# A change to a kernel

A Trainium2 kernel in raw Bass. Each change is traced through the code before it is run; then its result is given, and at the end why.

## The inputs

From the reference program:

~~~python
kernel_name = 'mk_seq_postln_d1_jaxref_r4_9dc92a'
_drawn_inputs = setup_inputs
def setup_inputs(seed: int=0):
    np.random.seed(seed)
    _w = jnp.asarray
    def _L0_attn_setup():
        import jax, jax.numpy as jnp
        import numpy as np
        D_MODEL = 256
        D_STATE = 64
        EXPAND = 2
        D_INNER = D_MODEL * EXPAND
        DT_RANK = 32
        B, L = (4, 1024)
        key = jax.random.key(seed)
        ks = jax.random.split(key, 8)
        s = lambda fan_in: 1.0 / np.sqrt(fan_in)
        return {'x': jax.random.normal(ks[0], (B, L, D_MODEL), dtype=jnp.float32), 'W_in': jax.random.uniform(ks[1], (2 * D_INNER, D_MODEL), minval=-s(D_MODEL), maxval=s(D_MODEL)), 'conv_w': jax.random.uniform(ks[2], (D_INNER, 1, 4), minval=-s(4), maxval=s(4)), 'conv_b': jax.random.uniform(ks[3], (D_INNER,), minval=-s(4), maxval=s(4)), 'W_x': jax.random.uniform(ks[4], (DT_RANK + 2 * D_STATE, D_INNER), minval=-s(D_INNER), maxval=s(D_INNER)), 'W_dt': jax.random.uniform(ks[5], (D_INNER, DT_RANK), minval=-s(DT_RANK), maxval=s(DT_RANK)), 'b_dt': jax.random.uniform(ks[6], (D_INNER,), minval=-s(DT_RANK), maxval=s(DT_RANK)), 'W_out': jax.random.uniform(ks[7], (D_MODEL, D_INNER), minval=-s(D_INNER), maxval=s(D_INNER))}
    _L0_attn_in = _L0_attn_setup()
    def _L0_ffn_setup():
        import jax, jax.numpy as jnp
        import numpy as np
        E = 16
        K = 4
        NG = 4
        TG = 2
        SCALE = 2.5
        NORM_TOPK = True
        H = 256
        I = 128
        SH_I = I * 2
        B, S = (2, 512)
        key = jax.random.key(seed)
        ks = jax.random.split(key, 9)
        def w(k, shape, fan_in):
            return jax.random.normal(k, shape, jnp.float32) * (1.0 / np.sqrt(fan_in))
        return {'hidden_states': jax.random.normal(ks[0], (B, S, H), jnp.float32), 'gate_w': w(ks[1], (E, H), H), 'gate_bias': jnp.zeros((E,), jnp.float32), 'Wg': w(ks[2], (E, I, H), H), 'Wu': w(ks[3], (E, I, H), H), 'Wd': w(ks[4], (E, H, I), I), 'Ws_g': w(ks[5], (SH_I, H), H), 'Ws_u': w(ks[6], (SH_I, H), H), 'Ws_d': w(ks[7], (H, SH_I), SH_I)}
    _L0_ffn_in = _L0_ffn_setup()
    _d = {'L0_attn_x': _L0_attn_in['x'], 'L0_attn_W_in': _L0_attn_in['W_in'], 'L0_attn_conv_w': _L0_attn_in['conv_w'], 'L0_attn_conv_b': _L0_attn_in['conv_b'], 'L0_attn_W_x': _L0_attn_in['W_x'], 'L0_attn_W_dt': _L0_attn_in['W_dt'], 'L0_attn_b_dt': _L0_attn_in['b_dt'], 'L0_attn_W_out': _L0_attn_in['W_out'], 'L0_ffn_gate_w': _L0_ffn_in['gate_w'], 'L0_ffn_gate_bias': _L0_ffn_in['gate_bias'], 'L0_ffn_Wg': _L0_ffn_in['Wg'], 'L0_ffn_Wu': _L0_ffn_in['Wu'], 'L0_ffn_Wd': _L0_ffn_in['Wd'], 'L0_ffn_Ws_g': _L0_ffn_in['Ws_g'], 'L0_ffn_Ws_u': _L0_ffn_in['Ws_u'], 'L0_ffn_Ws_d': _L0_ffn_in['Ws_d']}
    _x0 = _d['L0_attn_x']
    _d['L0_attn_x'] = jax.random.normal(jax.random.fold_in(jax.random.key(seed), 1), (2, 2048, 256), dtype=_x0.dtype)
    del _x0
    return _d
def setup_inputs(seed=0):
    import zlib
    import numpy as np
    out = dict(_drawn_inputs(seed))
    spreads = {'L0_ffn_gate_bias': (0.0, 0.1)}
    factors = {'L0_attn_W_x': 6.592, 'L0_attn_W_dt': 6.322, 'L0_attn_b_dt': 5.03}
    for name, (base, spread) in spreads.items():
        noise = np.random.default_rng([zlib.crc32(name.encode()), seed]).standard_normal(out[name].shape)
        drawn = base * np.exp(spread * noise) if base else spread * noise
        out[name] = jnp.asarray(drawn.astype(out[name].dtype))
    for name, factor in factors.items():
        out[name] = (out[name] * factor).astype(out[name].dtype)
    return out
~~~

## The kernel

This version passes the check below. Parts that the changes do not touch are left out, as marked.

~~~python
import concourse.bass as bass
from concourse import mybir
from contextlib import ExitStack
P = 128
F32 = mybir.dt.float32
F32R = mybir.dt.float32r
BF16 = mybir.dt.bfloat16
I32 = mybir.dt.int32
ALU = mybir.AluOpType
ACT = mybir.ActivationFunctionType
AX_X = mybir.AxisListType.X
EPS = 1e-5
# ... lines 13 to 18 left out
def mamba_moe(nc, x_tok, x_T, w_in_T, conv_w, conv_b, w_x_T, w_dt_T, b_dt, w_out_T,
              gate_w_T, gate_bias, wg_T, wu_T, wd_T, ws_g_T, ws_u_T, ws_d_T, out, seq_len):
    N, D = x_tok.shape
    DI = w_in_T.shape[1] // 2
    R = w_dt_T.shape[0]
    TAPS = conv_w.shape[2]
    E, _, I = wg_T.shape
# ... lines 26 to 29 left out
    KD, KI, KS = D // P, DI // P, SH // P
    NG = 4
# ... lines 32 to 50 left out
    with ExitStack() as ctx:
# ... lines 52 to 55 left out
        psum = ctx.enter_context(nc.psum_tensor("psum", [P, 8, T], F32))
        res = sb("res", [P, N // P, D])
        ident = sb("ident", [P, P])
# ... lines 59 to 77 left out
        segs = slice(LEAD, LEAD + NSEG)
# ... lines 79 to 93 left out
        win_hi, win_lo = (p1sb(n, [P, KD, 2 * DI], F32R) for n in ("win_hi", "win_lo"))
# ... lines 95 to 99 left out
        wdt = p1sb("wdt", [KDT, DI], F32R)
# ... lines 101 to 111 left out
        cw_taps = p1sb("cw_taps", [P, KI, TAPS])
        cbias = p1sb("cbias", [P, KI])
# ... lines 114 to 119 left out
        tri = p1sb("tri", [P, P], BF16)
        ones = p1sb("ones", [P, P], BF16)
        before = p1sb("before", [P, NG, NG])
# ... lines 123 to 151 left out
        p2sb = lambda name, shape, dt=F32: sb(name, shape, dt, p2)
        ew_gu_lo = p2sb("ew_gu_lo", [P, E, KD, 2 * I], F32R)
        ew_d_lo = p2sb("ew_d_lo", [P, E, D], F32R)
        tiles_in = p2sb("tiles_in", [P, RING, SUB, ROW])
        ew_gu_hi = p2sb("ew_gu_hi", [P, E, KD, 2 * I], F32R)
        g_act = p2sb("g_act", [P, SUB, I])
        IDS = 2 * RING
        y_ids = p2sb("y_ids", [P, IDS, SUB], I32)
        y_w = p2sb("y_w", [P, IDS, SUB])
        t_hi, t_lo = ([p2sb(f"{n}{i}", [P, KD, T], F32R) for i in range(2)] for n in ("t_hi", "t_lo"))
        e_act = p2sb("e_act", [P, SUB, I])
        a_hi, a_lo = p2sb("a_hi", [P, T], F32R), p2sb("a_lo", [P, T], F32R)
        y_out = [p2sb(f"y_out{i}", [P, SUB, D]) for i in range(2)]
        y_in = [p2sb(f"y_in{i}", [P, TOP, D]) for i in range(SUB)]
        y_out += y_in[0:2]
        y_out += [tiles_in[:, b, :, 0:D] for b in range(2)]
        ew_d_hi = p2sb("ew_d_hi", [P, E, D], F32R)
        p2.close()
        p3 = ctx.enter_context(ExitStack())
        LATE_IN = SUB * HT // 2
        y_in += [sb(f"y_in{SUB + i}", [P, TOP, D], F32, p3) for i in range(LATE_IN)]
        sb("between", [P, E * D + RING * SUB * ROW], F32, p3)
        y_in += [sb(f"y_in{SUB + i}", [P, TOP, D], F32, p3) for i in range(LATE_IN, 2 * LATE_IN)]
        assert LATE_IN * TOP * D <= E * KD * 2 * I
# ... lines 176 to 184 stand in the diff
            wout_mm ln_in bn bn_mv norm_step norm_ready x1_done xt_mm x1T_h x1T_l
            logit_mm logit_out gate_mm gate_sum gate_exp route_step sel_done rank_mm routed sent0 sent1 sent2
            sgu_mm ssilu h_done sd_mm res_done
            raw_in0 raw_in1 table_step table_mm table_done pad_at_done pad_ready pads_out w_high w_low w_stored gu_hi_in d_hi_in
            tile_in0 tile_in1 tile_in2 tile_in3 t_mm t_h t_l gu_mm g_silu e_mul at_mm a_h a_l y_mm
            y_evac y_id_done y_sent0_0 y_sent1_0 y_sent2_0 y_sent3_0 y_sent0_1 y_sent1_1 y_sent4_1 y_sent5_1
            y_in0 y_in1 y_in2 y_in3 y_in4 y_in5 y_in6 y_in7 y_in8 y_in9 y_in10 y_in11 y_in12 y_in13 y_in14 y_in15
            y_in16 y_in17 y_in18 y_in19 y_paired y_total
            y_used0 y_used1 y_used2 y_used3 y_paired_dve y_summed last_step cut_done
            o_bn o_agg o_norm o_ready o_done o_done_dve stored""".split()
        s = {n: sem(n) for n in names}
        def at_least_alone(eng, name, n):
            if isinstance(n, int):
                return at_least(eng, name, n)
            n = eng.to_reg(n)
            eng.wait_ge(s["ones_ready"], 1)
            eng.wait_ge(s[name], n)
        def at_least(eng, name, n):
            if isinstance(n, int) and n <= 0:
                return
            eng.wait_ge(s[name], n)
        TABLE_STEPS = (10, 35)
        def table_bank(h, i):
# ... lines 208 to 273 left out
        GU_PIECES, PIECES = E * GU_COLS // WCOLS, (E * GU_COLS + E * D_COLS) // WCOLS
        def piece(i, gu, d):
            if i < GU_PIECES:
                n = WCOLS // GU_COLS
                return gu[:, i * n:(i + 1) * n, :, :].rearrange("p e k i -> p (e k i)")
            n, i = WCOLS // D_COLS, i - GU_PIECES
            return d[:, i * n:(i + 1) * n, :].rearrange("p e d -> p (e d)")
        RAW_FIRST = E // 2
        PIECES_OF = [(0, 1, 2, 3), (4, 5, 6, 7), (8,), (9,), (10,), (11,)] + [()] * (NT - 6)
        assert sum(map(len, PIECES_OF)) == PIECES
        def up_bank(q):
            return 0 if q <= DEEP or (q - DEEP) % 2 == 0 else 2
        def x_turned(q, k):
            if q >= DEEP + 2:
                return psum[:, 5, :]
            return psum[:, 2 if k == 0 else 1 if q == 0 else 5, :]
        TABLE_TILE = HT + 2
        GU_FREE, D_FREE = (5, 13), 8
        LATE_GATE, LATE_RANKS, LATE_SENDS, LATE_TABLE = 0, 3, 3, 6
        DEEP = 5
        PADS_AT = (9, 10, 11, 11)
        HALO_STEPS = 5
        PAIRS = KI // 2
        def x_bank(c):
# ... lines 298 to 309 stand in the diff
        def _(sp_):
            def load_x(t):
                at_least(sp_, "x_hi_done", t)
                at_least(sp_, "x_lo_done", t)
                sp_.dma_start(xT[:, :, :], x_T.rearrange("(k p) n -> p k n", p=P)[:, :, bass.ds(t * T, T)]) \
                   .then_inc(s["xT_in"], 16)
            def load_tok(t):
                at_least(sp_, "x1_done", SUB * t)
                sp_.dma_start(xtok[:, :, :], x_tok.rearrange("(n p) d -> p n d", p=P)[:, bass.ds(t * SUB, SUB), :]) \
# ... lines 319 to 328 stand in the diff
                sp_.dma_start(wx[:, :, i * R:(i + 1) * R],
                              w_x_T.rearrange("(k p) n -> p k n", p=P)[:, :, 0:R]).then_inc(s["w_x_in"], 16)
            with nc.allow_non_contiguous_dma(reason="one row of 512 biases, once"):
                for i in range(2):
                    sp_.dma_start(wdt_f[3 * R + i:3 * R + i + 1, :].rearrange("o (c p) -> o c p", p=P),
                                  b_dt.rearrange("p c -> c p").unsqueeze(0)).then_inc(s["w_dt_in"], 16)
            load_x(1)
            sp_.dma_start(gw[:, :, :], gate_w_T.rearrange("(k p) n -> p k n", p=P)).then_inc(s["gate_in"], 16)
            for i, w in enumerate((ws_g_T, ws_u_T)):
                sp_.dma_start(wsgu_f[:, :, i * SH:(i + 1) * SH],
                              w.rearrange("(k p) n -> p k n", p=P)).then_inc(s["w_sgu_in"], 16)
            sp_.dma_start(wout[:, :, :], w_out_T.rearrange("(k p) n -> p k n", p=P)).then_inc(s["w_out_in"], 16)
            load_tok(0)
            sp_.dma_start(gbias[:, :], gate_bias.to_broadcast([P, E])).then_inc(s["bias_in"], 16)
            sp_.dma_start(wsd[:, :, :], ws_d_T.rearrange("(k p) n -> p k n", p=P)).then_inc(s["w_sd_in"], 16)
            for e in range(E):
                for i, w in enumerate((wg_T, wu_T)):
                    sp_.dma_start(raw_gu[:, e, :, i * I:(i + 1) * I],
                                  w[e, :, :].rearrange("(k p) i -> p k i", p=P)) \
                       .then_inc(s["raw_in0" if e < RAW_FIRST else "raw_in1"], 16)
            for e in range(0, E, SUB):
                sp_.dma_start(raw_d[:, e:e + SUB, :], wd_T[e:e + SUB, :, :].rearrange("e p d -> p e d")) \
                   .then_inc(s["raw_in1"], 16)
            def keep_high(i):
# ... lines 353 to 408 left out
            def load_tiles(j, u):
# ... lines 410 to 418 left out
                for i, first in enumerate(table_values(sp_, tile_at, q, IDLE)):
# ... lines 420 to 425 left out
                if q == RING - 1:
                    load_weights_down()
                for g in range(EQ):
                    if PADS_AT[g] == q:
                        at_least(sp_, "pad_at_done", 1)
                        pads(g)
            each_quad(load_tiles)
            def load_late(blocks):
                for b in blocks:
                    load_results(b // SUB, b % SUB, late_slot(b), 1)
            for g, i in block_beside(NQ - 1):
                load_results(g, i, i, g + 1)
            results_sent(sp_, 1, BQ)
            at_least(sp_, "gu_mm", NQ)
            load_late(MOST_BLOCKS)
            for first, end in zip((0, *CUTS), (*CUTS, SUB)):
                results_sent(sp_, 1, quads_done((NT - 1) * T + end * P))
                load_late(LAST_BLOCKS[first:end])
            for b, name, n in ((ACT_NORMED - SUB, "o_done", ACT_NORMED - 2), (ACT_NORMED, "o_done_dve", 2),
                               (ACT_NORMED + 2, "o_done_dve", 4)):
                at_least(sp_, name, n)
                sp_.dma_start(out.rearrange("(n p) d -> p n d", p=P)[:, b:b + 2, :],
                              res[:, b:b + 2, :]).then_inc(s["stored"], 16)
# ... lines 449 to 465 stand in the diff
            nc.gpsimd.iota(tok_row[:, :], pattern=[[TOP * (P - 1), SUB]], base=-1, channel_multiplier=TOP,
                           allow_small_or_imprecise_dtypes=True).then_inc(s["const_ready"], 1)
            nc.gpsimd.iota(counts[:, 0, :], pattern=[[CAP, E]], base=0, channel_multiplier=0,
                           allow_small_or_imprecise_dtypes=True).then_inc(s["const_ready"], 1)
            nc.gpsimd.iota(tile_no[:, :], pattern=[[0, 1]], base=0, channel_multiplier=1,
                           allow_small_or_imprecise_dtypes=True).then_inc(s["const_ready"], 1)
            nc.gpsimd.memset(pad_row[:, 0:D + E], 0.0)
            nc.gpsimd.memset(pad_row[:, D + E:ROW], float(TOP * N)).then_inc(s["pad_ready"], 1)
            def halo(t):
                n = HALO_STEPS * t
                at_least(pool, "halo_in", KI * t)
                at_least(pool, "halo_added", PAIRS * t)
                nc.gpsimd.tensor_tensor(halo_kept[:, :, :], halo_x[:, :, :],
                                        keep[:, bass.ds(t, 1)].unsqueeze(2).to_broadcast([P, KI, HALO]),
                                        ALU.mult).then_inc(s["halo_step"], 1)
                at_least(pool, "halo_step", n + 1)
                for h, k in ((halo_3, 0), (halo_2, 1), (halo_1, 2)):
                    nc.gpsimd.tensor_tensor(h[:, :, :], halo_kept[:, :, k:HALO],
                                            taps[:, :, k:k + 1].to_broadcast([P, KI, HALO - k]), ALU.mult) \
                             .then_inc(s["halo_step"], 1)
                at_least(pool, "halo_step", n + 3)
                nc.gpsimd.tensor_tensor(halo_3[:, :, 0:2], halo_3[:, :, 0:2], halo_2[:, :, :], ALU.add) \
                         .then_inc(s["halo_step"], 1)
                at_least(pool, "halo_step", n + HALO_STEPS)
# ... lines 490 to 505 left out
            pool.wait_ge(s["keep_one"], 2)
            pool.wait_ge(s["keep_ready"], N // seq_len)
            pool.wait_ge(s["consts_in"], 32)
# ... lines 509 to 549 left out
        def _(pe):
            def project(o, t, j):
                for k in range(KD):
                    mm = split_mm(pe, o, win_hi[:, k, j * P:(j + 1) * P], win_lo[:, k, j * P:(j + 1) * P],
                                  x_hi[:, k, :], x_lo[:, k, :], k == 0, k == KD - 1)
                return mm
            def x_proj(t, c):
                if c == 0:
                    at_least(pe, "x_hi_done", t + 1)
                    at_least(pe, "x_lo_done", t + 1)
                at_least(pe, "conv_step", HALO * (KI * t + c - 1))
                at_least(pe, "halo_in", KI * t + c - 1)
                project(psum[:, x_bank(c), :], t, c).then_inc(s["x_mm"], 1)
            def z_proj(t, c):
                if c == 0:
                    at_least(pe, "dt_lo", t)
                elif c == 1:
                    at_least(pe, "gate_sum", t - 1)
                    at_least(pe, "routed", t - 2)
                else:
                    at_least(pe, "z_evac", KI * t + c - 1)
                project(psum[:, z_bank(c), :], t, KI + c).then_inc(s["z_mm"], 1)
# ... lines 572 to 578 left out
            def dt_out(t, chunks):
# ... lines 580 to 582 left out
                for c in chunks:
                    if c == 2 and 0 < t < NT - 1:
                        at_least(pe, "sp_done", PAIRS * t + 1)
# ... lines 586 to 590 left out
            def out_proj(t):
                at_least(pe, "y_done", PAIRS * (t + 1))
                if t == 0:
                    pe.wait_ge(s["w_out_in"], 16)
# ... lines 595 to 610 left out
            def transposes(t):
                at_least(pe, "x1_done", SUB * (t + 1))
                for k in range(KD):
                    for b in range(SUB):
                        mm = pe.transpose(psum[:, 4 + k, b * P:(b + 1) * P], row[t % ROWS][:, b, k * P:(k + 1) * P], ident[:, :])
# ... lines 616 to 630 left out
            def gate_turn(t):
                at_least(pe, "logit_out", t + 1)
                for b in range(SUB):
                    mm = pe.transpose(psum[:, 3, b * 2 * E:(b + 1) * 2 * E], logits[:, b * P:(b + 1) * P],
                                      ident[0:2 * E, 0:2 * E])
                mm.then_inc(s["gate_mm"], 1)
            def shared_up(t, i):
                at_least(pe, "res_done", 2 * t)
                at_least(pe, "h_done", KS * t + i)
                for j in range(2):
                    c = slice(j * SH + i * P, j * SH + (i + 1) * P)
# ... lines 642 to 645 left out
            def ranks(t, logits_read):
# ... lines 647 to 650 left out
                pe.matmul(psum[:, 3, first:end], tri[:, :], sel_5[:, :, :].rearrange("p b e -> p (b e)"),
# ... lines 652 to 661 left out
                                       sel[:, b:b + 1, :].to_broadcast([P, n, E]), start=b == 0, stop=b == CUTS[-1] - 1)
                mm.then_inc(s["rank_mm"], 1)
            def shared_down(t, blocks=range(SUB)):
                at_least(pe, "h_done", KS * (t + 1))
                for b in blocks:
                    o = psum[:, 6 + b // 2, (b % 2) * D:(b % 2 + 1) * D]
                    for c in range(KS):
                        mm = pe.matmul(o, sh[:, c, b * P:(b + 1) * P], wsd[:, c, :], start=c == 0, stop=c == KS - 1)
                    if b % 2:
                        mm.then_inc(s["sd_mm"], 1)
            def table_mm(h):
                at_least(pe, "table_step", sum(TABLE_STEPS[:h + 1]))
                if h == 0:
                    at_least(pe, "dt_lo", NT)
                for i, v in enumerate((tile_ef, tile_row)):
                    mm = pe.matmul(table_bank(h, i), v[:, :], ident[:, 0:LISTED[h]], start=True, stop=True)
                mm.then_inc(s["table_mm"], 1)
            def first_tile():
                x_proj(1, 0)
                dt_out(0, range(0, 2))
                x_proj(1, 1)
                dt_out(0, range(2, KI))
                z_proj(1, 0)
# ... lines 685 to 694 stand in the diff
            def tile(t):
                dt_out(t, range(0, 2))
                if t > 1:
                    shared_down(t - 2, range(2, SUB))
                    gate_turn(t - 1)
                x_proj(t + 1, 0)
# ... lines 701 to 708 stand in the diff
                x_proj(t + 1, 2)
                out_proj(t)
                z_proj(t + 1, 1)
                x_proj(t + 1, 3)
                shared_up(t - 1, 1)
                z_proj(t + 1, 2)
                z_proj(t + 1, 3)
                transposes(t)
# ... lines 717 to 728 stand in the diff
                x_proj(0, c)
            pe.wait_ge(s["win_h"], 2)
# ... lines 731 to 739 stand in the diff
            pe.wait_ge(s["wdt_h"], 1)
            pe.wait_ge(s["wdt_l"], 1)
            pe.wait_ge(s["dt_ones"], 1)
            first_tile()
            pe.wait_ge(s["tri_ready"], 1)
            pe.wait_ge(s["ones_ready"], 1)
            pe.wait_ge(s["wsgu_h"], 1)
            pe.wait_ge(s["wsgu_l"], 1)
            pe.wait_ge(s["w_sd_in"], 16)
            for t in range(1, NT - 1):
                tile(t)
            def tile_experts(q):
                return table_values(pe, tile_e, q, E - 1)
            def turn_x(j, u, ks=range(KD)):
                q, slot, turn, par = quad(j, u)
                at_least(pe, f"tile_in{slot}", 16 * SUB * (turn + 1))
                for k in ks:
                    if q >= DEEP + 2:
                        at_least(pe, "t_l", KD * q + k)
                    at_least(pe, "t_l", KD * (q - 1) + k + 1)
                    if is_first(j, u):
                        at_least(pe, "conv_step", HALO * KI * NT)
                        at_least(pe, "halo_in", KI * NT)
                    for i in range(SUB):
                        mm = pe.transpose(x_turned(q, k)[:, i * P:(i + 1) * P],
                                          tiles_in[:, slot, i, k * P:(k + 1) * P], ident[:, :])
                    mm.then_inc(s["t_mm"], 1)
            def gate_up(j, u, experts):
# ... lines 768 to 775 left out
                for i, e in enumerate(experts):
                    o = psum[:, up_bank(q) + i // 2, (i % 2) * 2 * I:(i % 2 + 1) * 2 * I]
                    r = slice(i * P, (i + 1) * P)
# ... lines 779 to 784 left out
            def turn_act(j, u):
# ... lines 786 to 788 left out
                for i in range(SUB):
                    mm = pe.transpose(psum[:, 4, i * P:(i + 1) * P], e_act[:, i, :], ident[:, :])
                mm.then_inc(s["at_mm"], 1)
            def down(j, u, experts):
# ... lines 793 to 798 left out
                for i, e in enumerate(experts):
                    o = psum[:, 6 + i // 2, (i % 2) * D:(i % 2 + 1) * D]
                    r = slice(i * P, (i + 1) * P)
# ... lines 802 to 864 left out
            for b in LATE_BLOCKS[:-1]:
# ... lines 866 to 874 left out
                mm = pe.matmul(sum_of(b // SUB, b % SUB), ident[:, :], res[:, b, :], start=True, stop=False)
                for k in range(terms):
                    mm = pe.matmul(sum_of(b // SUB, b % SUB), ident[:, :], y_in[u][:, k, :], start=False,
# ... lines 878 to 880 left out
        def _(act):
            A = nc.scalar.activation
            def split_x(t):
# ... lines 884 to 886 left out
                A(x_hi[:, :, :], xT[:, :, :], ACT.Copy).then_inc(s["x_hi_done"], 1)
            def conv_in(t, chunks):
                for c in chunks:
                    at_least(act, "x_mm", KI * t + c + 1)
                    at_least(act, "halo_done", t + 1)
                    at_least(act, "m_done", KI * (t - 1) + c + 1)
                    at_least(act, "wx_mm", t)
                    A(xc[:, c, :], psum[:, x_bank(c), :], ACT.Identity, bias=cbias[:, c:c + 1],
                      scale=taps[:, c, HALO:HALO + 1]).then_inc(s["x_evac"], 1)
                    A(halo_x[:, c, :], psum[:, x_bank(c), T - HALO:T], ACT.Copy).then_inc(s["halo_in"], 1)
            def silu_z(t, chunks):
                for c in chunks:
                    at_least(act, "z_mm", KI * t + c + 1)
                    at_least(act, "m_done", KI * (t - 1) + c + 1)
                    A(zs[:, c, :], psum[:, z_bank(c), :], ACT.Silu).then_inc(s["z_evac"], 1)
            def silu_xc(t, chunks):
                for c in chunks:
                    at_least(act, "halo_added", PAIRS * t + c // 2 + 1)
                    A(xc[:, c, :], xc[:, c, :], ACT.Silu).then_inc(s["xc_done"], 1)
            def dt_high(t):
                at_least(act, "wx_mm", t + 1)
                at_least(act, "wdt_mm", KI * t)
                A(dt[0:3 * R, :], psum[0:3 * R, DT_BANK, :], ACT.Copy).then_inc(s["dt_hi"], 1)
            def abs_part(t, chunks):
                for c in chunks:
                    at_least(act, "wdt_mm", KI * t + c + 1)
                    at_least(act, "y_done", PAIRS * t)
                    A(sp[:, c, :], psum[:, dt_bank(t, c), :], ACT.Abs).then_inc(s["abs_done"], 1)
            def log_part(t, chunks):
                for c in chunks:
                    at_least(act, "abs_done", KI * t + c + 1)
                    A(sp[:, c, :], sp[:, c, :], ACT.Exp, scale=-1.0).then_inc(s["exp_done"], 1)
                for c in chunks:
                    at_least(act, "exp_done", KI * t + c + 1)
                    A(sp[:, c, :], sp[:, c, :], ACT.Ln, bias=1.0).then_inc(s["ln_done"], 1)
            def normalize(t):
# ... lines 923 to 925 left out
                for b in range(SUB):
                    A(row[t % ROWS][:, b, 0:D], xtok[:, b, :], ACT.Identity, bias=shift[:, b:b + 1],
                      scale=rstd[:, b:b + 1]).then_inc(s["x1_done"], 1)
            def x1T_high(t):
                at_least(act, "sgu_mm", KS * t)
                at_least(act, "logit_mm", t)
                for k in range(KD):
                    at_least(act, "xt_mm", KD * t + k + 1)
                    A(x1T_hi[:, k, :], psum[:, 4 + k, :], ACT.Copy).then_inc(s["x1T_h"], 1)
            def gate_out(t):
                at_least(act, "logit_mm", t + 1)
                A(logits[:, :], psum[0:2 * E, 3, :], ACT.Copy).then_inc(s["logit_out"], 1)
            def gate_exp(t):
                at_least(act, "gate_sum", t + 1)
                A(score[:, :, :], score[:, :, :], ACT.Exp, scale=-1.0).then_inc(s["gate_exp"], 1)
            def shared_silu(t, i):
                at_least(act, "sgu_mm", KS * t + i + 1)
                A(sg[:, i, :], psum[:, 6, :], ACT.Silu).then_inc(s["ssilu"], 1)
            def shared_weights_high():
                act.wait_ge(s["w_sgu_in"], 32)
                A(wsgu_hi[:, :, :], wsgu_f, ACT.Copy).then_inc(s["wsgu_h"], 1)
            def weights_high(i):
# ... lines 948 to 953 left out
                A(w_hi_now[:, :], piece(i, raw_gu, raw_d), ACT.Copy).then_inc(s["w_high"], 1)
            def first_tile():
                conv_in(1, range(0, 1))
                abs_part(0, range(0, 2))
                conv_in(1, range(1, 2))
# ... lines 959 to 961 left out
                conv_in(1, range(2, KI))
# ... lines 963 to 969 left out
            def tile(t, more=True):
# ... lines 971 to 973 left out
                conv_in(t + 1, range(0, 2))
                abs_part(t, range(2, KI))
                log_part(t, range(2, KI))
                gate_exp(t - 1)
                if t < 2:
                    weights_high(PIECES_OF[t][0])
                silu_z(t + 1, range(0, 1))
                shared_silu(t - 1, 0)
                conv_in(t + 1, range(2, 3))
                silu_xc(t + 1, range(0, 2))
                silu_z(t + 1, range(1, 2))
                conv_in(t + 1, range(3, KI))
                for i in PIECES_OF[t][1:2] if t < 2 else PIECES_OF[t]:
                    weights_high(i)
                shared_silu(t - 1, 1)
                normalize(t)
                tile_end(t, more)
            def tile_end(t, more=True):
                silu_z(t + 1, range(2, KI))
                silu_xc(t + 1, range(2, KI))
                for i in PIECES_OF[t][2:3]:
                    weights_high(i)
                x1T_high(t)
                if more:
                    split_x(t + 2)
                dt_high(t + 1)
# ... lines 1000 to 1013 stand in the diff
            act.wait_ge(s["w_dt_in"], 80)
            A(wdt[:, :], wdt_f, ACT.Copy).then_inc(s["wdt_h"], 1)
            silu_xc(0, range(0, 2))
            conv_in(0, range(3, KI))
            silu_z(0, range(3, KI))
            split_x(1)
            silu_xc(0, range(2, KI))
# ... lines 1021 to 1027 stand in the diff
            act.wait_ge(s["wsgu_l"], 1)
            for t in range(1, NT - 1):
                tile(t, t < NT - 2)
            def x_high(j, u, k):
                q, slot, turn, par = quad(j, u)
                at_least(act, "t_mm", KD * q + k + 1)
                at_least(act, "gu_mm", q - 1)
                A(t_hi[par][:, k, :], x_turned(q, k), ACT.Copy).then_inc(s["t_h"], 1)
            def gate_silu(j, u):
                q, slot, turn, par = quad(j, u)
                at_least(act, "gu_mm", q + 1)
                at_least(act, "e_mul", q)
                A(g_act[:, :, :], psum[:, up_bank(q):up_bank(q) + 2, :].rearrange("p a (b i) -> p (a b) i", i=2 * I)[:, :, 0:I],
                  ACT.Silu).then_inc(s["g_silu"], 1)
            def act_high(j, u):
                q, slot, turn, par = quad(j, u)
                at_least(act, "at_mm", q + 1)
                at_least(act, "y_mm", q)
                A(a_hi[:, :], psum[:, 4, :], ACT.Copy).then_inc(s["a_h"], 1)
            def result(j, u):
                q, slot, turn, par = quad(j, u)
                at_least(act, "y_mm", q + 1)
                out_free(act, j, u)
                at_least(act, "y_id_done", 2 * SUB * (q + 1))
                for i in range(SUB):
                    ins = A(y_out[out_slot(j, u)][:, i, :], psum[:, 6 + i // 2, (i % 2) * D:(i % 2 + 1) * D], ACT.Copy,
                            scale=y_w[:, q % IDS, i:i + 1])
                ins.then_inc(s["y_evac"], 1)
            def result_rows(j, u):
                q, slot, turn, par = quad(j, u)
                y_left(act, j, u - IDS)
                for i, e in enumerate(table_values(act, tile_e, q, E - 1)):
                    A(y_ids[:, q % IDS, i:i + 1], tiles_in[:, slot, i, bass.ds(D + E + e, 1)], ACT.Copy) \
                     .then_inc(s["y_id_done"], 1)
                    A(y_w[:, q % IDS, i:i + 1], tiles_in[:, slot, i, bass.ds(D + e, 1)], ACT.Copy) \
# ... lines 1063 to 1067 left out
            def out_norm(k):
                first, end = NORMS[k]
                at_least(act, "o_ready", k + 1)
                for b in range(first, min(end, ACT_NORMED)):
                    g, i = b // SUB, b % SUB
                    A(res[:, b, :], sum_of(g, i) if g >= HG else res[:, b, :], ACT.Identity,
# ... lines 1074 to 1139 left out
        def _(dve):
            V = nc.vector
            def f32(ap):
                return ap.bitcast(F32)
# ... lines 1144 to 1161 left out
            def conv(t, c):
                n = HALO * (KI * t + c)
                at_least(dve, "x_evac", KI * t + c + 1)
                at_least(dve, "halo_in", KI * t + c + 1)
                for d in range(1, HALO + 1):
                    if d > 1:
                        at_least(dve, "conv_step", n + d - 1)
                    V.scalar_tensor_tensor(xc[:, c, d:T], psum[:, x_bank(c), 0:T - d],
                                           taps[:, c, HALO - d:HALO - d + 1], xc[:, c, d:T],
                                           ALU.mult, ALU.add).then_inc(s["conv_step"], 1)
            def conv_halo(t, i):
                at_least(dve, "conv_step", HALO * (KI * t + 2 * i + 2))
                at_least(dve, "halo_done", t + 1)
                c = slice(2 * i, 2 * i + 2)
                V.tensor_tensor(xc[:, c, 0:HALO], xc[:, c, 0:HALO], halo_3[:, c, :], ALU.add) \
                 .then_inc(s["halo_added"], 1)
            def dt_low(t):
                at_least(dve, "dt_hi", t + 1)
                V.tensor_tensor(dt[R:2 * R, :], psum[R:2 * R, 2, :], f32(dt[R:2 * R, :]), ALU.subtract) \
                 .then_inc(s["dt_lo"], 1)
            def softplus(t, i):
                c = slice(2 * i, 2 * i + 2)
                at_least(dve, "ln_done", KI * t + 2 * i + 2)
                bank = dt_bank(t, 2 * i)
                V.scalar_tensor_tensor(sp[:, c, :], psum[:, bank:bank + 2, :], 0.0, sp[:, c, :],
                                       ALU.max, ALU.add).then_inc(s["sp_done"], 1)
                at_least(dve, "sp_done", PAIRS * t + i + 1)
                at_least(dve, "m_done", KI * t + 2 * i + 2)
                V.tensor_tensor(m[:, c, :], m[:, c, :], sp[:, c, :], ALU.mult).then_inc(s["y_done"], 1)
            def x_low(t):
# ... lines 1192 to 1194 left out
                V.tensor_tensor(x_lo[:, :, :], xT[:, :, :], f32(x_hi[:, :, :]), ALU.subtract) \
                 .then_inc(s["x_lo_done"], 1)
            def weights_low(i):
                at_least(dve, "w_high", i + 1)
                V.tensor_tensor(piece(i, ew_gu_lo, ew_d_lo), piece(i, raw_gu, raw_d), f32(w_hi_now[:, :]), ALU.subtract) \
# ... lines 1200 to 1222 left out
            def x1T_low(t):
                for k in range(KD):
                    at_least(dve, "x1T_h", KD * t + k + 1)
                    V.tensor_tensor(x1T_lo[:, k, :], psum[:, 4 + k, :], f32(x1T_hi[:, k, :]), ALU.subtract) \
# ... lines 1227 to 1264 left out
            def pick(t):
# ... lines 1266 to 1270 left out
                step(V.tensor_tensor(cb, cb, before[:, :, :].unsqueeze(1).to_broadcast([P, SUB, NG, NG]), ALU.mult), t)
                step(V.tensor_tensor(ca, ca, cb, ALU.add), t)
                step(V.tensor_reduce(g1[:, :], ca.rearrange("p b g k -> p (b g) k"), axis=AX_X, op=ALU.add), t)
                step(V.tensor_scalar(gcap[:, :], g1[:, :], GROUPS_KEPT - 0.5, -CAP_STEP, ALU.subtract, ALU.mult), t)
# ... lines 1275 to 1306 left out
            def place(t):
# ... lines 1308 to 1322 left out
                V.tensor_scalar(row_id[t % ROWS][:, :, :], pos8[:, :, 0:TOP], 1.0, None, ALU.subtract).then_inc(s["routed"], 1)
# ... lines 1324 to 1332 left out
            def first_table():
                then(V.tensor_tensor(full_i, counts[:, HT, :], region, ALU.subtract))
# ... lines 1335 to 1344 left out
            def second_sizes():
# ... lines 1346 to 1352 left out
                for i, v in enumerate(ends_of):
                    then(V.scalar_tensor_tensor(ntile_i[:, i * E:(i + 1) * E], v, float(P - 1), region,
                                                ALU.add, ALU.subtract))
# ... lines 1356 to 1358 left out
                first = slice(LEAD, LEAD + E)
                then(V.tensor_scalar(taken[:, first], full_ends[:, :], float(EARLY), None, ALU.min))
                then(V.tensor_tensor(full[:, :], taken[:, first], taken[:, 0:E], ALU.subtract))
# ... lines 1362 to 1366 left out
                then(V.tensor_tensor(seg_len[:, 0:E], tiles_to[:, 0:E], full[:, :], ALU.subtract))
                then(V.tensor_tensor(seg_len[:, E:NSEG], tiles_to[:, E:NSEG], tiles_to[:, 0:NSEG - E], ALU.subtract))
                then(V.tensor_tensor(row_step[:, 0:NSEG], starts[:, 1:NSEG + 1], starts[:, 0:NSEG], ALU.subtract))
# ... lines 1370 to 1387 left out
            def table_out(h):
                at_least(dve, "table_mm", h + 1)
                for i, v in enumerate((tile_e, tile_at)):
                    first = sum(LISTED[:h])
                    V.tensor_copy(v[:, first:first + LISTED[h]], table_bank(h, i)).then_inc(s["table_done"], 1)
            def first_tile():
                conv(1, 0)
                conv(1, 1)
# ... lines 1396 to 1398 left out
                conv(1, 2)
                conv(1, 3)
# ... lines 1401 to 1403 left out
                V.tensor_tensor(wsgu_lo[:, :, :], wsgu_f, f32(wsgu_hi[:, :, :]), ALU.subtract).then_inc(s["wsgu_l"], 1)
# ... lines 1405 to 1412 left out
            def tile(t, more=True):
# ... lines 1414 to 1417 left out
                conv(t + 1, 0)
# ... lines 1419 to 1421 left out
                conv(t + 1, 1)
# ... lines 1423 to 1426 left out
                conv(t + 1, 2)
# ... lines 1428 to 1435 left out
                conv(t + 1, 3)
                conv_halo(t + 1, 1)
                if t < 2:
                    weights_low(PIECES_OF[t][1])
                shared_act(t - 1, 1)
                route(t - 1)
                pick(t - 1)
                x1T_low(t)
                if t < 2:
                    weights_low(PIECES_OF[t][2])
                dt_low(t + 1)
                if more:
                    x_low(t + 2)
                choose(t - 1)
                if t < 2:
                    weights_low(PIECES_OF[t][3])
            V.memset(keep[:, :], 1.0).then_inc(s["keep_one"], 1)
            V.memset(halo_x[:, :, :], 0.0).then_inc(s["keep_one"], 1)
            V.memset(dt[3 * R:KDT, :].bitcast(F32), 1.0).then_inc(s["dt_ones"], 1)
            dve.wait_ge(s["keep_one"], 2)
            for t in range(0, NT, seq_len // T):
                V.memset(keep[:, t:t + 1], 0.0).then_inc(s["keep_ready"], 1)
            V.memset(ones_f[:, :, :], 1.0).then_inc(s["pre_zero"], 1)
            V.memset(block_start[:, :, 1:E], 1.0).then_inc(s["pre_zero"], 1)
# ... lines 1460 to 1473 stand in the diff
            dve.wait_ge(s["wdt_h"], 1)
            dve.wait_ge(s["id_ready"], 1)
            low, bias = slice(2 * R, 3 * R), slice(3 * R, KDT)
            V.tensor_tensor(wdt_f[bias, :], wdt_f[bias, :], f32(wdt[bias, :]), ALU.subtract).then_inc(s["wdt_step"], 1)
            V.tensor_scalar(wdt[bias, :], f32(wdt[bias, :]), ident[bias, 3 * R:3 * R + 1], None, ALU.mult) \
             .then_inc(s["wdt_step"], 1)
            dve.wait_ge(s["wdt_step"], 2)
            V.scalar_tensor_tensor(wdt[bias, :], wdt_f[bias, :], ident[bias, 3 * R + 1:3 * R + 2], f32(wdt[bias, :]),
                                   ALU.mult, ALU.add).then_inc(s["wdt_step"], 1)
            dve.wait_ge(s["wdt_step"], 3)
            V.tensor_tensor(wdt[low, :], wdt_f[low, :], f32(wdt[low, :]), ALU.subtract).then_inc(s["wdt_l"], 1)
            dt_low(0)
            dve.wait_ge(s["gw_h"], 1)
            V.tensor_tensor(gw_lo, gw[:, :, :], f32(gw_hi), ALU.subtract).then_inc(s["gw_l"], 1)
            dve.wait_ge(s["before_ready"], 1)
            dve.wait_ge(s["const_ready"], 3)
            dve.wait_ge(s["bias_in"], 16)
            dve.wait_ge(s["pre_zero"], 4)
            first_tile()
            for t in range(1, NT - 1):
                tile(t, t < NT - 2)
            def turned_low(j, u, k):
                q, slot, turn, par = quad(j, u)
                at_least(dve, "t_h", KD * q + k + 1)
                V.tensor_tensor(t_lo[par][:, k, :], x_turned(q, k), f32(t_hi[par][:, k, :]), ALU.subtract) \
# ... lines 1499 to 1505 left out
            def act_low(j, u):
                q, slot, turn, par = quad(j, u)
                at_least(dve, "a_h", q + 1)
                V.tensor_tensor(a_lo[:, :], psum[:, 4, :], f32(a_hi[:, :]), ALU.subtract).then_inc(s["a_l"], 1)
# ... lines 1510 to 1618 left out
            for n, b in enumerate(MOST_BLOCKS[2:]):
# ... lines 1620 to 1627 left out
            for n, b in enumerate(LAST_BLOCKS):
# ... lines 1629 to 1652 left out
_ORDER = ("x_tok x_T w_in_T conv_w conv_b w_x_T w_dt_T b_dt w_out_T gate_w_T gate_bias "
          "wg_T wu_T wd_T ws_g_T ws_u_T ws_d_T").split()
def kernel(L0_attn_x, L0_attn_W_in, L0_attn_conv_w, L0_attn_conv_b, L0_attn_W_x, L0_attn_W_dt, L0_attn_b_dt,
# ... lines 1656 to 1665 left out
    laid = {
        "x_tok": x, "x_T": x.T,
        "w_in_T": np.asarray(L0_attn_W_in).T,
        "conv_w": np.asarray(L0_attn_conv_w).reshape(-1, 128, 4).transpose(1, 0, 2),
        "conv_b": per_channel(L0_attn_conv_b),
# ... lines 1671 to 1693 left out
~~~

## The check

Each version is built for the chip and then run in the instruction-level simulator with its race detector on. The run must end, and the outputs must be finite and agree with the reference within bounds. A version can fail by a data race, a semaphore race, a deadlock, NaN or inf, wrong values, a read of memory that it has not written, or a refusal by the build. The simulator fills memory that was never written with NaN and refuses most reads of bytes that still belong to an earlier tile.

## Change 1, to the kernel above

~~~diff
--- before.py
+++ after.py
@@ -176,9 +176,9 @@
         win_f = sp[:, :, :].rearrange("p a b -> p (a b)").rearrange("p (k n) -> p k n", k=KD)
         wsgu_f = sh[:, :, :]
         wdt_f = sg[0:KDT, 0, :]
-        names = """w_in_x_in w_in_z_in w_x_in w_dt_in w_out_in gate_in w_sgu_in w_sd_in consts_in bias_in
+        names = """w_in_x0_in w_in_x1_in w_in_z0_in w_in_z1_in w_x_in w_dt_in w_out_in gate_in w_sgu_in w_sd_in consts_in bias_in
             win_h win_l wdt_h wdt_l wdt_step gw_h gw_l wsgu_h wsgu_l
-            ones_ready keep_one keep_ready pre_zero id_zero id_ready tri_one tri_ready before_one before_ready const_ready
+            ones_ready keep_one keep_ready pre_zero pool_set id_ready tri_ready before_ready const_ready
             xT_in xtok_in x_hi_done x_lo_done x_mm z_mm x_evac z_evac halo_in halo_step halo_done conv_step halo_added
             xc_done m_done
             wx_mm dt_hi dt_lo dt_ones wdt_mm abs_done exp_done ln_done sp_done y_done
@@ -298,12 +298,15 @@
             return c % 2
         DT_BANK = 2
         SPARE_BANK = 6
+        WARM_TILES = 3
         def dt_bank(t, c):
             if c < 2:
                 return 4 + c
             return c - 2 if t == NT - 1 else 4 + c if t == 0 else 2 + c
         def z_bank(c):
             return 2 + c % 2
+        def win_half(i):
+            return slice(i * DI // 2, (i + 1) * DI // 2)
         block = ctx.enter_context(nc.Block())
         taps = cw_taps
         @block.sync
@@ -319,10 +322,9 @@
                    .then_inc(s["xtok_in"], 16)
             load_x(0)
             win_from = w_in_T.rearrange("(k p) n -> p k n", p=P)
-            sp_.dma_start(win_f[:, :, 0:DI], win_from[:, :, 0:DI]).then_inc(s["w_in_x_in"], 16)
-            sp_.dma_start(win_f[:, :, DI:2 * DI], win_from[:, :, DI:2 * DI]).then_inc(s["w_in_z_in"], 16)
-            sp_.dma_start(cw_taps[:, :, :], conv_w).then_inc(s["consts_in"], 16)
-            sp_.dma_start(cbias[:, :], conv_b).then_inc(s["consts_in"], 16)
+            for i in range(2):
+                for name, c in ((f"w_in_x{i}_in", win_half(i)), (f"w_in_z{i}_in", win_half(2 + i))):
+                    sp_.dma_start(win_f[:, :, c], win_from[:, :, c]).then_inc(s[name], 16)
             for i in range(3):
                 sp_.dma_start(wdt_f[i * R:(i + 1) * R, :], w_dt_T).then_inc(s["w_dt_in"], 16)
             for i in range(3):
@@ -449,17 +451,17 @@
             at_least(sp_, "stored", 16 * STORES)
         @block.gpsimd
         def _(pool):
-            nc.gpsimd.memset(ident[:, :], 0.0).then_inc(s["id_zero"], 1)
-            pool.wait_ge(s["id_zero"], 1)
+            nc.gpsimd.memset(ident[:, :], 0.0).then_inc(s["pool_set"], 1)
+            pool.wait_ge(s["pool_set"], 1)
             nc.gpsimd.affine_select(out=ident[:, :], in_=ident[:, :], compare_op=ALU.not_equal, fill=1.0,
                                     base=0, pattern=[[-1, P]], channel_multiplier=1).then_inc(s["id_ready"], 1)
-            nc.gpsimd.memset(tri[:, :], 1.0).then_inc(s["tri_one"], 1)
-            pool.wait_ge(s["tri_one"], 1)
+            nc.gpsimd.memset(tri[:, :], 1.0).then_inc(s["pool_set"], 1)
+            pool.wait_ge(s["pool_set"], 2)
             nc.gpsimd.affine_select(out=tri[:, :], in_=tri[:, :], compare_op=ALU.is_gt, fill=0.0,
                                     base=0, pattern=[[1, P]], channel_multiplier=-1).then_inc(s["tri_ready"], 1)
             nc.gpsimd.memset(ones[:, :], 1.0).then_inc(s["ones_ready"], 1)
-            nc.gpsimd.memset(before[:, :, :], 1.0).then_inc(s["before_one"], 1)
-            pool.wait_ge(s["before_one"], 1)
+            nc.gpsimd.memset(before[:, :, :], 1.0).then_inc(s["pool_set"], 1)
+            pool.wait_ge(s["pool_set"], 3)
             nc.gpsimd.affine_select(out=before[:, :, :], in_=before[:, :, :], compare_op=ALU.is_gt, fill=0.0,
                                     base=0, pattern=[[1, NG], [-1, NG]], channel_multiplier=0) \
                      .then_inc(s["before_ready"], 1)
@@ -685,10 +687,12 @@
                 z_proj(1, 1)
                 x_proj(1, 2)
                 x_proj(1, 3)
+                at_least(pe, "sp_done", 1)
+                spin(11, 4)
                 out_proj(0)
                 z_proj(1, 2)
                 z_proj(1, 3)
-                spin(6)
+                spin(13, 6)
                 transposes(0)
                 dt_in(1)
                 gate(0)
@@ -701,8 +705,11 @@
                 if t == 1:
                     gate_turn(t - 1)
                 x_proj(t + 1, 1)
+                if t < WARM_TILES:
+                    z_proj(t + 1, 0)
                 dt_out(t, range(2, KI))
-                z_proj(t + 1, 0)
+                if t >= WARM_TILES:
+                    z_proj(t + 1, 0)
                 shared_up(t - 1, 0)
                 if t > 1:
                     ranks(t - 2, t)
@@ -717,12 +724,12 @@
                 dt_in(t + 1)
                 shared_down(t - 1, range(0, 2))
                 gate(t)
-            def spin(n):
+            def spin(n, bank=SPARE_BANK):
                 for _ in range(n):
-                    pe.matmul(psum[:, SPARE_BANK, 0:P], ident[:, :], ident[:, :], start=True, stop=True)
+                    pe.matmul(psum[:, bank, 0:P], ident[:, :], ident[:, :], start=True, stop=True)
             pe.wait_ge(s["id_ready"], 1)
             at_least(pe, "x_hi_done", 1)
-            spin(14)
+            spin(5)
             pe.wait_ge(s["win_h"], 1)
             pe.wait_ge(s["win_l"], 1)
             for c in range(2):
@@ -731,9 +738,14 @@
             pe.wait_ge(s["win_l"], 2)
             for c in range(2):
                 z_proj(0, c)
-            for c in range(2, KI):
-                x_proj(0, c)
-                z_proj(0, c)
+            pe.wait_ge(s["win_h"], 3)
+            pe.wait_ge(s["win_l"], 3)
+            x_proj(0, 2)
+            pe.wait_ge(s["win_h"], 4)
+            pe.wait_ge(s["win_l"], 4)
+            z_proj(0, 2)
+            x_proj(0, 3)
+            z_proj(0, 3)
             spin(7)
             pe.wait_ge(s["w_x_in"], 48)
             dt_in(0)
@@ -1000,14 +1012,17 @@
                 for i in PIECES_OF[t][3:]:
                     weights_high(i)
                 nc.scalar.preload_act_table_set("natural_log_exp_and_others")
+            act.dma_start(cw_taps[:, :, :], conv_w).then_inc(s["consts_in"], 16)
+            act.dma_start(cbias[:, :], conv_b).then_inc(s["consts_in"], 16)
             nc.scalar.preload_act_table_set("silu_and_others")
             split_x(0)
-            act.wait_ge(s["w_in_x_in"], 16)
-            A(win_hi[:, :, 0:DI], win_f[:, :, 0:DI], ACT.Copy).then_inc(s["win_h"], 1)
-            act.wait_ge(s["w_in_z_in"], 16)
-            A(win_hi[:, :, DI:2 * DI], win_f[:, :, DI:2 * DI], ACT.Copy).then_inc(s["win_h"], 1)
-            act.wait_ge(s["consts_in"], 32)
-            conv_in(0, range(0, 2))
+            for i in range(2):
+                for name, c in ((f"w_in_x{i}_in", win_half(i)), (f"w_in_z{i}_in", win_half(2 + i))):
+                    act.wait_ge(s[name], 16)
+                    A(win_hi[:, :, c], win_f[:, :, c], ACT.Copy).then_inc(s["win_h"], 1)
+                    if name == "w_in_x1_in":
+                        act.wait_ge(s["consts_in"], 32)
+                        conv_in(0, range(0, 2))
             silu_z(0, range(0, 2))
             conv_in(0, range(2, 3))
             silu_z(0, range(2, 3))
@@ -1021,7 +1036,7 @@
             dt_high(0)
             act.wait_ge(s["gate_in"], 16)
             A(gw_hi, gw[:, :, :], ACT.Copy).then_inc(s["gw_h"], 1)
-            act.wait_ge(s["win_l"], 2)
+            act.wait_ge(s["win_l"], 4)
             act.wait_ge(s["wdt_l"], 1)
             nc.scalar.preload_act_table_set("natural_log_exp_and_others")
             first_tile()
@@ -1460,14 +1475,16 @@
             V.memset(block_start[:, :, 0:1], 0.0).then_inc(s["pre_zero"], 1)
             V.memset(sel_5[:, SUB:, :], 0.0).then_inc(s["pre_zero"], 1)
             x_low(0)
-            for i in range(2):
-                part = slice(i * DI, (i + 1) * DI)
-                dve.wait_ge(s["win_h"], i + 1)
-                V.tensor_tensor(win_lo[:, :, part], win_f[:, :, part], f32(win_hi[:, :, part]), ALU.subtract) \
-                 .then_inc(s["win_l"], 1)
-            dve.wait_ge(s["consts_in"], 32)
+            for n, i in enumerate((0, 2, 1, 3)):
+                dve.wait_ge(s["win_h"], n + 1)
+                V.tensor_tensor(win_lo[:, :, win_half(i)], win_f[:, :, win_half(i)], f32(win_hi[:, :, win_half(i)]),
+                                ALU.subtract).then_inc(s["win_l"], 1)
+                if n == 2:
+                    dve.wait_ge(s["consts_in"], 32)
+                    conv(0, 0)
             for c in range(KI):
-                conv(0, c)
+                if c > 0:
+                    conv(0, c)
                 if c % 2:
                     conv_halo(0, c // 2)
             x_low(1)
~~~

### Trace

1. The diff, hunk by hunk.
 - Names: `w_in_x_in`/`w_in_z_in` become four semaphores, and `id_zero`, `tri_one`, `before_one` become `pool_set`.
 - Helpers: `WARM_TILES = 3` and `win_half(i)`.
 - SP: four DMAs into `win_f` (the bytes of `sp`). The `cw_taps` and `cbias` loads leave this queue.
 - Pool: the setup waits count on `pool_set`.
 - PE `first_tile`: a `sp_done` wait, `spin(11, 4)` on bank 4, and `spin(13, 6)` on bank 6.
 - PE `tile`: for t<3, `z_proj(t + 1, 0)` (bank 2) goes before `dt_out(t, range(2, KI))`.
 - PE start: `spin` takes a bank, 14 becomes 5, and waits for `win_h`/`win_l` 3 and 4 appear.
 - ACT: two constant DMAs, four `win_hi` copies with `conv_in(0, range(0, 2))` after the third, and a wait for `win_l` 4.
 - DVE: four `win_lo` pieces with `conv(0, 0)` after the third.

2. Semaphores by name. Two names become four and three become one, so the total is unchanged. Printed users of the old names are all in changed hunks; the lines left out cannot be checked for others.

3. Weight halves. D=256 gives KD=2, and DI=512. `slice(i * DI // 2, (i + 1) * DI // 2)` gives columns 0:256, 256:512, 512:768, 768:1024. The SP loop loads x0=half 0, z0=half 2, x1=half 1, z1=half 3. ACT waits the matching name for 16 each, so `win_h` reaches 1, 2, 3, 4 in that order. DVE enumerates `(0, 2, 1, 3)` and waits `n + 1`, which is the same order. Each load has its own semaphore, so partial increments of two DMAs cannot mix.

4. PE reads of those halves. `project` takes columns j*128. x_proj(0,0..1) need half 0 (`win_l` 1). z_proj(0,0..1) use j=4,5, columns 512:768, half 2 (`win_l` 2). x_proj(0,2) and (0,3) use half 1 (`win_l` 3), and z_proj(0,2) and (0,3) use half 3 (`win_l` 4). Both `win_h` and `win_l` are waited each time, and every part is written before it is read.

5. Does the new start order make a cycle? ACT now stops in `conv_in(0, range(0, 2))` before the fourth copy.
 - It needs `x_mm` 1 and 2. PE gives them after `win_l` 1, with x_proj's `conv_step` thresholds at -3 and 0, which return at once.
 - It needs `halo_done` 1. Pool waits `keep_one`, `keep_ready` (DVE memsets ahead of `x_low(0)`) and `consts_in` 32 (ACT's own first two DMAs). The instruction that increments `halo_done` is left out; at t=0 the printed `halo` has zero thresholds on `halo_in` and `halo_added`, and its `halo_step` waits count Pool's own increments.
 - DVE at n=2 needs `win_h` 3, which ACT increments before `conv_in`. It then runs `conv(0, 0)`, needing `x_evac` 1 and `halo_in` 1, which ACT gives with no need for n=3.
 - PE then waits `win_l` 3, and x_proj(0,2) waits `conv_step` 3 and `halo_in` 1; both come from that point.
 - ACT then does z1, DVE n=3, and PE gets `win_l` 4. z_proj(0,2) waits `z_evac` 1, from `silu_z(0, range(0, 2))`, whose `z_mm` 1 and 2 were posted earlier. x_proj(0,3) waits `conv_step` 6, from conv(0,1) after the DVE loop.
 Every wait points to something already reachable, so there is no cycle.

6. DVE `conv` counts. conv(0,0) has n=0 and waits 1 and 2 internally; conv(0,1) starts at n=3. `if c > 0` skips the second c=0 call only, and `conv_halo(0, 0)` still fires at c=1 with `conv_step` 6. Twelve increments for tile 0, as before. Taps are covered by `dve.wait_ge(s["consts_in"], 32)` ahead of the first conv.

7. Reuse of `win_f`. It is `sp`, which abs_part(0) writes. ACT waits `win_l` 4 before `first_tile()`, so all four DVE reads are done; ACT's own reads were completed before DVE's through `win_h`. Left at 2 this would have raced; 4 closes it.

8. Constants on the ACT queue. Both loads increment `consts_in` by 16 and every reader waits for the full 32. The Trainium skill's DMA page says only the full count shows the data landed, and with 32 over two loads both are complete. A DMA issued from ACT is HWDGE, and these are plain copies without a cast.

9. `pool_set`. Only Pool increments it, at values 1, 2, 3, each waited before the next memset is issued. Each wait has one possible set of increments, and each affine_select follows its own memset.

10. `spin(11, 4)`: does bank 4 still hold delta of tile 0? dt_bank(0,c)=4+c, so banks 4 to 7. Bank 4 is read by abs_part(0,0) on ACT and by softplus(0,0), which reads `psum[:, 4:6, :]`. PE waits `sp_done` 1, incremented by that very read; softplus waited `ln_done` 2, after `exp_done` and `abs_done`, so ACT's read is ordered too. Bank 5 is not written. Does the wait hang? `out_proj(0)` next waits `y_done` 2, which already requires `sp_done` 1, so nothing new is demanded. The next printed bank-4 writer is `transposes(0)`, on PE as well; out_proj's banks are left out, but PE writes land in issue order and the spin's result is unread.

11. `spin(13, 6)` sits after `out_proj(0)`, whose `y_done` 2 lies behind softplus(0,1), the reader of banks 6 and 7. `spin(5)` and `spin(7)` run on bank 6 before any dt_out. The operand `ident` is ready through `id_ready`. Start=True clears bits of a bank in which no printed group is open.

12. Moved `z_proj(t + 1, 0)`, t=1 and 2. It writes bank 2, last used by dt_in(t) and read by dt_high and dt_low. Its own wait is `at_least(pe, "dt_lo", t + 1)`, so dt_low(t), which followed ACT's `dt_hi`, is finished. dt_out(t,2..3) write banks 4 and 5, so the swap shares no bank. Can it stall? `dt_low(t)` was issued in the previous DVE tile, ahead of anything dt_out(t,2) feeds. ACT takes abs_part(t,2..) before silu_z(t+1,0); PE does not wait on that silu before dt_out. At t=3 to 6 the old order stands. `z_mm` and `wdt_mm` each keep their own sequence.

13. Weighing. No printed path gives a fault. The riskiest new access is the bank-4 spin against tile 0's delta reads, closed by `at_least(pe, "sp_done", 1)`; next is the `sp` overwrite, closed by `act.wait_ge(s["win_l"], 4)`. The remaining risk lies in lines left out. The forecast is that the version will pass.

Verdict before the run: it passes the check (chance of passing: 92 in 100).

### Result

The version passed the check. It also gave the right result on a Trainium2 chip.

## Why change 1 passed

A near version failed with a semaphore race:

~~~text
SemaphoreRace: Activation (I-10422) waits for semaphore $100 w_in_x_in >= 16, which can be met by SP (I-53) (incremented it to 16) and also by SP (I-55) (incremented it to 32): on hardware the wait may pass after either.
~~~

From that version to this one (the hunks that bear on the fault; one other is left out):

~~~diff
--- before.py
+++ after.py
@@ -177,7 +177,7 @@
         wsgu_f = sh[:, :, :]
         wdt_f = sg[0:KDT, 0, :]
-        names = """w_in_x_in w_in_z_in w_x_in w_dt_in w_out_in gate_in w_sgu_in w_sd_in consts_in bias_in
+        names = """w_in_x0_in w_in_x1_in w_in_z0_in w_in_z1_in w_x_in w_dt_in w_out_in gate_in w_sgu_in w_sd_in consts_in bias_in
             win_h win_l wdt_h wdt_l wdt_step gw_h gw_l wsgu_h wsgu_l
-            ones_ready keep_one keep_ready pre_zero id_zero id_ready tri_one tri_ready before_one before_ready const_ready
+            ones_ready keep_one keep_ready pre_zero pool_set id_ready tri_ready before_ready const_ready
             xT_in xtok_in x_hi_done x_lo_done x_mm z_mm x_evac z_evac halo_in halo_step halo_done conv_step halo_added
             xc_done m_done
@@ -324,5 +324,5 @@
             win_from = w_in_T.rearrange("(k p) n -> p k n", p=P)
             for i in range(2):
-                for name, c in (("w_in_x_in", win_half(i)), ("w_in_z_in", win_half(2 + i))):
+                for name, c in ((f"w_in_x{i}_in", win_half(i)), (f"w_in_z{i}_in", win_half(2 + i))):
                     sp_.dma_start(win_f[:, :, c], win_from[:, :, c]).then_inc(s[name], 16)
             for i in range(3):
@@ -1018,8 +1018,8 @@
             split_x(0)
             for i in range(2):
-                for name, c in (("w_in_x_in", win_half(i)), ("w_in_z_in", win_half(2 + i))):
-                    at_least(act, name, 16 * (i + 1))
+                for name, c in ((f"w_in_x{i}_in", win_half(i)), (f"w_in_z{i}_in", win_half(2 + i))):
+                    act.wait_ge(s[name], 16)
                     A(win_hi[:, :, c], win_f[:, :, c], ACT.Copy).then_inc(s["win_h"], 1)
-                    if i == 1 and name == "w_in_x_in":
+                    if name == "w_in_x1_in":
                         act.wait_ge(s["consts_in"], 32)
                         conv_in(0, range(0, 2))
~~~

The easiest place to break is the loading of `win_f` in four pieces. The SP queue issues x half 0, z half 0, x half 1, z half 1 back to back, so two x loads and two z loads can be in flight together.

In the near version both x loads increment `w_in_x_in`. Its wait `at_least(act, name, 16 * (i + 1))` asks for 16 at i = 0. The message says that wait can be met by SP I-53 (to 16) and also by SP I-55 (to 32); these are likely x half 0 and x half 1. The rule that decides the case is this: of two DMAs' increments on one semaphore, one that a wait did not count races with it when it is ordered neither after the wait nor after the increment that the wait counted.

The Trainium skill's DMA page gives the harm on a chip. A load's engines finish independently, so the second load's early completions can fill the count to 16 while part of the first is still stale. ACT would then copy stale weights into `win_hi`. The near version on a chip: not run.

This version gives each load its own semaphore through `f"w_in_x{i}_in"` and `f"w_in_z{i}_in"`, each waited with `act.wait_ge(s[name], 16)`. Only that load can supply the 16. `consts_in` is still shared by two loads, but its printed waits ask for 32, the full sum of both.

The trace in hindsight. The forecast was right. Step 3 decided it: "Each load has its own semaphore, so partial increments of two DMAs cannot mix".

Step 7 is false in "Left at 2 this would have raced". PE waits `win_l` 4 before z_proj(0,2). ACT's `silu_z(0, range(2, 3))` needs that projection's `z_mm` 3, and abs_part(0) needs a `wdt_mm` issued later still. So `win_l` 4 already precedes the overwrite of `sp`, and "4 closes it" credits a second guard.

Steps 5, 10 and 12 rested partly on left-out lines: the `halo_done` increment, the banks of out_proj, and dt_in. The passing runs showed no fault there.

To carry over. When one load is split into several DMAs in flight, check that each partial wait has a semaphore that only its own DMA increments, that a shared semaphore is waited only for the full sum, or that each increment a wait does not count is ordered after the wait or after the increments it counts.
